# A change to a kernel

A Trainium2 kernel in Tile for eight cores. Each change is traced through the code before it is run; then its result is given, and at the end why.

## The inputs

From the reference program:

~~~python
kernel_name = 'mk_decoder_preln_d1_seqx_r4_b41b0b'
~~~

The reference program's inputs, by name, type and shape, before any split over the cores:

~~~text
x: bfloat16 [2, 512, 512]
ctx_2048: bfloat16 [2, 1024, 512]
L0_attn_Wq: bfloat16 [512, 512]
L0_attn_Wk: bfloat16 [512, 512]
L0_attn_Wv: bfloat16 [512, 512]
L0_attn_Wo: bfloat16 [512, 512]
L0_attn_gamma: bfloat16 [32]
L0_attn_beta: bfloat16 [32]
L0_xattn_Wq: bfloat16 [512, 512]
L0_xattn_bq: bfloat16 [512]
L0_xattn_Wkv: bfloat16 [512, 1024]
L0_xattn_bkv: bfloat16 [1024]
L0_xattn_Wp: bfloat16 [512, 512]
L0_xattn_bp: bfloat16 [512]
L0_ffn_gate_w: bfloat16 [8, 512]
L0_ffn_w1: bfloat16 [8, 352, 512]
L0_ffn_w2: bfloat16 [8, 352, 512]
L0_ffn_w3: bfloat16 [8, 512, 352]
L0_ffn_sw1: bfloat16 [704, 512]
L0_ffn_sw2: bfloat16 [704, 512]
L0_ffn_sw3: bfloat16 [512, 704]
~~~

## The kernel

This version passes the check below. Parts that the changes do not touch are left out, as marked.

~~~python
import math
import numpy as np
import ml_dtypes
import concourse.bass as bass
from concourse import mybir
F32 = mybir.dt.float32
# ... lines 7 to 12 stand in the diff
AX = mybir.AxisListType
ET = mybir.EngineType
GROUPS = [list(range(8))]
CORES = ("core_a", "core_b", "hbm")
LN255 = math.log(255.0)
QS = 1.0 / math.sqrt(32.0)
def input_shard_spec():
    return {
        "x": ("core_a", ("core_b", "hbm"), None),
        "ctx_2048": ("core_a", ("core_b", "hbm"), None),
        "L0_attn_Wq": (CORES, None),
        "L0_attn_Wk": (CORES, None),
        "L0_attn_Wv": (CORES, None),
        "L0_ffn_w1": (CORES, None, None),
        "L0_ffn_w2": (CORES, None, None),
        "L0_ffn_w3": (CORES, None, None),
    }
def _const_tables():
    p = np.arange(128)
    ident = np.eye(128)
    same = (p[:, None] // 32) == (p[None, :] // 32)
    cent = np.eye(128) - same / 32.0
    tri = (p[:, None] <= p[None, :]).astype(np.float64)
# ... lines 36 to 46 stand in the diff
    ctab, stab = _const_tables()
    cdram = nc.inline_tensor(ctab, name="ctab")
    sdram = nc.inline_tensor(stab, name="stab")
    def vcopy(out, in_):
        V.tensor_copy(out, in_)
    def scopy(out, in_):
        S.copy(out, in_)
    def exchange(cc, sem, out, in_, **pattern):
        inc = cc.remote_dma_broadcast_einops(out, in_, remote_sem=cc.sems[sem], **pattern)
        cc.wait_inc(cc.sems[sem], inc, acquire=[out])
    GATHER = dict(repeat="R p f -> S p R f")
    SWAP = dict(rearrange="R P S F -> S P R F")
    with (
        tc.sbuf_pool(name="w", bufs=1) as W,
        tc.sbuf_pool(name="wk", bufs=2) as K,
    ):
        lpool = tc.sbuf_pool(name="L", bufs=1)
        L = lpool.__enter__()
        xpool = tc.psum_pool(name="px", bufs=1)
        PX = xpool.__enter__()
        ppool = tc.psum_pool(name="p1", bufs=1)
        PS = ppool.__enter__()
        def pss(shape=(128, 2, 512), dt=F32):
            return PS.tile(list(shape), dt, name="s", tag="s", bufs=2)
        def psb(shape=(128, 512), dt=F32):
            return PS.tile(list(shape), dt, name="b", tag="b", bufs=3)
        def pst8():
            return psb((128, 8, 128), BF)
        def pso(shape=(128, 512)):
            return PX.tile(list(shape), F32, name="o", tag="o", bufs=1)
        def rstd(mv, n, name):
            rs = K.tile([128, n], F32, name=name, bufs=1)
            V.tensor_scalar(rs[:], mv, 1e-5, None, ALU.add)
            G.tensor_tensor(rs[:], rs[:], mhalf[:, 0:n], ALU.pow)
            return rs
        def ln_row(src, name):
            st = K.tile([128, 6], F32, name=name + "st", bufs=1)
            mv = K.tile([128, 2], F32, name=name + "mv", bufs=1)
            V.bn_stats(st[:], src)
            V.bn_aggr(mv[:], st[:])
            return mv, rstd(mv[:, 1:2], 1, name + "rs")
        def transpose4(src, name, copy, get):
            ps = get()
            for i in range(4):
                P.transpose(ps[:, i, :], src[:, i * 128 : (i + 1) * 128], ident)
            o = W.tile([128, 4, 128], BF, name=name)
            copy(o[:], ps[:, 0:4, :])
            return o
        xnA = L.tile([128, 8, 512], BF, name="xnA")
        vamall = W.tile([128, 8, 4], F32, name="vamall")
        KT = W.tile([128, 8, 4, 256], BF, name="KT", tag="KT")
        VA = W.tile([128, 8, 2, 512], BF, name="VA", tag="VA")
        oA = W.tile([128, 8, 64], BF, name="oA")
        man = tc.manual_schedule(engines={ET.PE, ET.DVE, ET.Activation, ET.Pool, ET.SP})
        man.__enter__()
        col = tc.collective(
            replica_groups=GROUPS,
            shared_outs=[xnA[:], vamall[:], KT[:], VA[:], oA[:]],
            sems=5,
        )
        cc = col.__enter__()
        gb = W.tile([32, 2], BF, name="gb")
        S.dma_start(out=gb[:, 0:1], in_=ins["L0_attn_gamma"][:].unsqueeze(1))
        S.dma_start(out=gb[:, 1:2], in_=ins["L0_attn_beta"][:].unsqueeze(1))
        xown = W.tile([128, 512], BF, name="xown")
        D.dma_start(out=xown[:], in_=ins["x"][0])
        cons = W.tile([128, 516], BF, name="cons")
        S.dma_start(out=cons[:], in_=cdram[:, :])
        ident, cent, rep, bo = cons[:, 0:128], cons[:, 128:256], cons[:, 256:384], cons[:, 384:388]
        tri = cons[:, 388:516]
        w64 = L.tile([64, 3, 512], BF, name="w64")
        for i, n in enumerate(("L0_attn_Wq", "L0_attn_Wk", "L0_attn_Wv")):
            D.dma_start(out=w64[:, i, :], in_=ins[n][:, :])
        brow = W.tile([1, 2048], BF, name="brow")
        S.dma_start(out=brow[:, 0:1024], in_=ins["L0_xattn_bkv"][:].unsqueeze(0))
        cx = L.tile([128, 2, 512], BF, name="cx")
        D.dma_start(out=cx[:], in_=ins["ctx_2048"][0].rearrange("(a p) c -> p a c", p=128))
        wkv = L.tile([128, 4, 1024], BF, name="wkv")
# ... lines 125 to 135 stand in the diff
        ones = W.tile([1, 256], BF, name="ones")
        G.memset(ones[:], 1.0)
        wact = K.tile([1, 1], F32, name="wact", bufs=1)
        S.activation(wact[:], mhalf[0:1, 0:1], AF.Exp)
        wz = W.tile([128, 512], BF, name="wz")
        V.memset(wz[:], 0.0)
        def keep_warm(n, get):
            pw = get()
            for _ in range(n):
                P.matmul(pw[:], wz[:, 0:128], wz[:], start=True, stop=True)
        keep_warm(8, psb)
        mv, rs = ln_row(xown[:], "l1")
        pb = psb()
        P.matmul(pb[:, 0:2], rep[0:32, :], gb[:], start=True, stop=True)
        gcol = W.tile([128, 2], F32, name="gcol")
        bcol = W.tile([128, 1], BF, name="bcol")
        scopy(gcol[:], pb[:, 0:2])
        scopy(bcol[:], pb[:, 1:2])
        xn = L.tile([128, 512], BF, name="xn")
        V.tensor_scalar(xn[:], xown[:], mv[:, 0:1], rs[:], ALU.subtract, ALU.mult)
        ps = psb((128, 4, 128), BF)
        for i in range(4):
            P.transpose(ps[:, i, :], xn[:, i * 128 : (i + 1) * 128], ident)
        xnS = L.tile([128, 512], BF, name="xnS")
        vcopy(xnS[:], ps[:].rearrange("p a b -> p (a b)"))
# ... lines 161 to 168 stand in the diff
            t = pool.tile([128, 4, n], BF, name=name)
            eng.dma_start(out=t[:], in_=ins[name][:, :].rearrange("(a p) c -> p a c", p=128))
# ... lines 171 to 198 stand in the diff
        for i in range(8):
            P.transpose(ps[:, i, :], cx[:, i % 2, (i // 2) * 128 : (i // 2 + 1) * 128], ident)
        scopy(cxT[:].rearrange("p a (t b) -> p (a t) b", t=2), ps[:])
        wT = L.tile([128, 3, 4, 64], BF, name="wT")
        ps = pss()
        psv = ps[:].rearrange("p a (m c o) -> p (a m) c o", m=2, c=4)
        for m in range(3):
            for c in range(4):
                P.matmul(psv[:, m, c, :], w64[:, m, c * 128 : (c + 1) * 128], (cent if m < 2 else ident)[0:64, 0:64], start=True, stop=True)
        scopy(wT[:], psv[:, 0:3, :, :])
        pb = psb()
        P.matmul(pb[:, 0:1], cent, bcol[:], start=True, stop=True)
        betac = W.tile([128, 1], F32, name="betac")
        scopy(betac[:], pb[:, 0:1])
        kq = L.tile([128, 2, 512], BF, name="kq")
        kqi = L.tile([128, 2, 512], I16, name="kqi")
        am = K.tile([128, 2, 16], F32, name="am", bufs=1)
        iv = K.tile([128, 2, 16], F32, name="iv", bufs=1)
        pks = []
        for c in range(2):
            pk = psb()
            pks.append(pk[:].rearrange("p (h d) -> p h d", d=32))
            P.matmul(pk[:], ones[:, 0:128], brow[:, 0:512], start=True, stop=False)
            for a in range(4):
                P.matmul(pk[:], cxT[:, a, c * 128 : (c + 1) * 128], wkv[:, a, 0:512], start=False, stop=a == 3)
            V.tensor_reduce(am[:, c, :], pks[c], AX.X, ALU.max, apply_absolute_value=True)
        V.tensor_scalar(am[:], am[:], 1.0 / 127.0, 1e-8, ALU.mult, ALU.max)
        V.reciprocal(iv[:], am[:])
        for c in range(2):
            V.tensor_tensor(kqi[:, c, :].rearrange("p (h d) -> p h d", d=32), pks[c], iv[:, c, :].unsqueeze(2).to_broadcast([128, 16, 32]), ALU.mult)
        G.tensor_tensor(
            kq[:].rearrange("p c (h d) -> p (c h) d", d=32),
            kqi[:].rearrange("p c (h d) -> p (c h) d", d=32),
            am[:].rearrange("p a b -> p (a b)").unsqueeze(2).to_broadcast([128, 32, 32]),
            ALU.mult,
        )
        ps = pss()
        for m in range(2):
            for c in range(4):
                for b in range(2):
                    P.matmul(ps[64 * b : 64 * b + 64, m, :], wT[:, m, c, :], xnA[:, 4 * b : 4 * b + 4, c * 128 : (c + 1) * 128], start=c == 0, stop=c == 3)
        qkT = L.tile([128, 2, 512], BF, name="qkT")
        sq = L.tile([128, 2, 512], BF, name="sq")
        S.activation(qkT[:, 0, :], ps[:, 0, :], AF.Identity, bias=betac[:], scale=1.0)
        V.tensor_scalar(qkT[:, 1, :], ps[:, 1, :], betac[:], None, ALU.add)
        pvv = pso()
        for blk in range(8):
            for c in range(4):
                P.matmul(pvv[:, blk * 64 : blk * 64 + 64], xnA[:, blk, c * 128 : (c + 1) * 128], wT[:, 2, c, :], start=c == 0, stop=c == 3)
        aT = [L.tile([128, 4, n], BF, name=f"aT{t}") for t, n in enumerate((512, 384, 384))]
        aTs = [aT[0][:], aT[1][:], aT[2][:, :, 0:256], aT[2][:, :, 256:384]]
        psc = {}
        def scores(k):
            psc[k] = (pss(), pss())
            for t, c in (((0, 0),), ((1, 0),), ((2, 0), (3, 256)))[k]:
                n = 512 - 128 * t
                for bh in (0, 2, 1, 3):
                    r = slice(32 * bh, 32 * bh + 32)
                    P.matmul(psc[k][bh // 2][:, bh % 2, c : c + n], qkT[r, 1, t * 128 : (t + 1) * 128], qkT[r, 0, t * 128 : 512], start=True, stop=True)
        def square(k, i):
            n = 512 if k == 0 else 384
            S.activation(aT[k][:, 2 * i : 2 * i + 2, :], psc[k][i][:, :, 0:n], AF.Square)
        def causal(t):
            m = aTs[t][:, :, 0:128]
            V.tensor_tensor(m, m, tri.unsqueeze(1).to_broadcast([128, 4, 128]), ALU.mult)
# ... lines 264 to 272 left out
        for m in range(2):
            V.tensor_tensor(sq[:, m, :], qkT[:, m, :], qkT[:, m, :], ALU.mult)
        pv = psb()
        for m in range(2):
            for t in range(4):
                P.matmul(pv[:, 16 * m + 4 * t : 16 * m + 4 * t + 4], sq[:, m, t * 128 : (t + 1) * 128], bo, start=True, stop=True)
        ve = L.tile([128, 2, 4, 4], F32, name="ve")
        V.tensor_scalar(ve[:].rearrange("p a b c -> p (a b c)"), pv[:, 0:32], 1e-5, None, ALU.add)
        rkv = L.tile([128, 4, 4], F32, name="rkv")
        V.reciprocal(rkv[:], ve[:, 1, :, :])
        den0 = L.tile([128, 2, 4, 2], F32, name="den0")
        for b in range(2):
            V.tensor_scalar(den0[:, b], ve[:, 0, :, 2 * b : 2 * b + 2], 32e-5, None, ALU.mult)
        vx = L.tile([128, 4, 4, 33], BF, name="vx")
        for b in range(2):
            V.tensor_tensor(
                vx[:, :, 2 * b : 2 * b + 2, 0:32],
                pvv[:, 256 * b : 256 * b + 256].rearrange("p (t h d) -> p t h d", t=4, h=2),
                rkv[:, :, 2 * b : 2 * b + 2].unsqueeze(3).to_broadcast([128, 4, 2, 32]),
                ALU.mult,
            )
        vcopy(vx[:, :, :, 32:33], rkv[:].unsqueeze(3))
        vam = W.tile([128, 4], F32, name="vam")
        vT = L.tile([128, 4, 256], F32, name="vT")
        pvTs = []
        def values(half):
            pvT = psb((128, 2, 256))
            pvTs.append(pvT)
            for a in range(2):
                j = 2 * half + a
                P.matmul(pvT[:, a, :], brow[:, 512 + j * 128 : 640 + j * 128], ones[:], start=True, stop=False)
                for c in range(4):
                    P.matmul(pvT[:, a, :], wkv[:, c, 512 + j * 128 : 640 + j * 128], cxT[:, c, :], start=False, stop=c == 3)
            V.tensor_reduce(vam[:, 2 * half : 2 * half + 2], pvT[:], AX.X, ALU.max, apply_absolute_value=True)
        values(0)
        scores(1)
        square(1, 0)
        square(1, 1)
        causal(0)
        values(1)
        exchange(cc, 1, vamall[:], vam[:], **GATHER)
        scores(2)
        square(2, 0)
        square(2, 1)
        for half in range(2):
            S.copy(vT[:, 2 * half : 2 * half + 2, :], pvTs[half][:])
        causal(1)
        causal(2)
        causal(3)
        pav = pss()
        for tq in range(4):
            weighted(tq)
        o1 = L.tile([128, 2, 4, 2, 32], BF, name="o1")
        pov = pav[:, :, 0:264].rearrange("p a (x d) -> p a x d", d=33)
        den = K.tile([128, 2, 8], F32, name="den", bufs=1)
        V.tensor_tensor(den[:], pov[:, :, :, 32], den0[:].rearrange("p a t h -> p a (t h)"), ALU.add)
        V.reciprocal(den[:], den[:])
        V.tensor_tensor(o1[:].rearrange("p b t h d -> p b (t h) d"), pov[:, :, :, 0:32], den[:].unsqueeze(3).to_broadcast([128, 2, 8, 32]), ALU.mult)
        exchange(cc, 4, oA[:], o1[:].rearrange("p b t h d -> p (b t) (h d)"), **SWAP)
        ksl = W.tile([128, 4, 256], BF, name="ksl")
        ps = pst8()
        for i in range(8):
            P.transpose(ps[:, i, :], kq[:, i % 2, (i // 2) * 128 : (i // 2 + 1) * 128], ident)
        scopy(ksl[:].rearrange("p a (t b) -> p (a t) b", t=2), ps[:])
        exchange(cc, 2, KT[:].rearrange("p r a b -> p r (a b)"), ksl[:].rearrange("p a b -> p (a b)"), **GATHER)
        vs = K.tile([128, 4], F32, name="vs", bufs=1)
        vi = K.tile([128, 4], F32, name="vi", bufs=1)
        V.tensor_reduce(vs[:], vamall[:].rearrange("p r j -> p j r"), AX.X, ALU.max)
        V.tensor_scalar(vs[:], vs[:], 1.0 / 127.0, 1e-8, ALU.mult, ALU.max)
        V.reciprocal(vi[:], vs[:])
        vqi = L.tile([128, 4, 256], I16, name="vqi")
        vq = L.tile([128, 4, 256], BF, name="vq")
        for j in range(4):
# ... lines 346 to 379 stand in the diff
        ps = pst8()
        for i in range(8):
            P.transpose(ps[:, i, :], vq[:, i % 4, bass.ds(i // 4, 128, step=2)], ident)
        scopy(vsl[:].rearrange("p c (j b) -> p (c j) b", j=4), ps[:])
        exchange(cc, 3, VA[:].rearrange("p r a b -> p r (a b)"), vsl[:].rearrange("p a b -> p (a b)"), **GATHER)
        col.__exit__(None, None, None)
        py = pso()
        P.matmul(py[:], ident, xown[:], start=True, stop=False)
        for j in range(4):
            P.matmul(py[:], o1T[:, j, :], woT[:, j, :], start=False, stop=j == 3)
        mv, rs = ln_row(py[:], "l2")
        x1 = W.tile([128, 512], F32, name="x1")
        ffn_w12(1, (scopy, scopy))
        scopy(x1[:], py[:])
        xn2 = W.tile([128, 512], BF, name="xn2")
        V.tensor_scalar(xn2[:], py[:], mv[:, 0:1], rs[:], ALU.subtract, ALU.mult)
        xn2T = transpose4(xn2[:], "xn2T", vcopy, pst8)
        pq = pso()
        P.matmul(pq[:], ones[:, 0:128], brow[:, 1024:1536], start=True, stop=False)
        for a in range(4):
            P.matmul(pq[:], xn2T[:, a, :], wq2[:, a, :], start=False, stop=a == 3)
        ffn_w3((scopy, scopy))
        pqv = pq[:].rearrange("p (h d) -> p h d", d=32)
        qam = K.tile([128, 16], F32, name="qam", bufs=1)
        qiv = K.tile([128, 16], F32, name="qiv", bufs=1)
        qqi = W.tile([128, 16, 32], I16, name="qqi")
        qn = W.tile([128, 16, 32], BF, name="qn")
        qzv = qz[:].rearrange("p (j g) q -> p j g q", g=4)
        V.tensor_reduce(qam[:], pqv, AX.X, ALU.max, apply_absolute_value=True)
        V.tensor_scalar(qam[:], qam[:], QS / 127.0, 1e-8, ALU.mult, ALU.max)
        V.reciprocal(qiv[:], qam[:])
        V.tensor_scalar(qiv[:], qiv[:], -QS, None, ALU.mult)
        def quantise(a, b, eng):
            V.tensor_tensor(qqi[:, a:b, :], pqv[:, a:b, :], qiv[:, a:b].unsqueeze(2).to_broadcast([128, b - a, 32]), ALU.mult)
            eng.tensor_tensor(qn[:, a:b, :], qqi[:, a:b, :], qam[:, a:b].unsqueeze(2).to_broadcast([128, b - a, 32]), ALU.mult)
        def spread(a, b, get):
            ps = get()
            for i in range(a // 4, b // 4):
                P.transpose(ps[:, i - a // 4, :], qn[:, 4 * i : 4 * i + 4, :].rearrange("p h d -> p (h d)"), ident)
            for g in range(4):
                r = slice(32 * g, 32 * g + 32)
                (vcopy if g < 2 else scopy)(qzv[r, a // 4 : b // 4, g, :], ps[r, 0 : (b - a) // 4, :])
        quantise(0, 4, V)
        spread(0, 4, pst8)
        quantise(4, 16, G)
        gT = W.tile([128, 4, 8], BF, name="gT")
        ps = pst8()
        for a in range(4):
            P.transpose(ps[:, a, 0:8], gwn[:, a * 128 : (a + 1) * 128], ident[0:8, 0:8])
        vcopy(gT[:], ps[:, 0:4, 0:8])
        ppool.__exit__(None, None, None)
# ... lines 431 to 444 stand in the diff
        PIECES = ((4, 2), (6, 2), (0, 4))
        SLOTS, FIRST = {2: 2, 4: 2}, 1
        sp, mn, es, rTs, pts, raws = {}, {}, {}, {}, {}, {}
        def st_S(h, x):
            if h > 15:
                return
            r0, n = PIECES[x]
            ps = PS.tile([128, n, 256], F32, name=f"S{n}", tag=f"S{n}", bufs=SLOTS[n])
            for u in range(n // 2):
                P.matmul(ps[:, 2 * u : 2 * u + 2, :], qz[:, h, :], KT[:, r0 + 2 * u : r0 + 2 * u + 2, h // 4, :], start=True, stop=True)
            sp[h, x] = ps
        def st_red(h, x):
            if h > 15:
                return
            prev = mn.get(h)
            mn[h] = K.tile([128, 1], F32, name="mn", bufs=8)
            junk = K.tile([128, PIECES[x][1] * 256], BF, name="junk", bufs=1)
            V.tensor_scalar(
                junk[:], sp[h, x][:].rearrange("p a b -> p (a b)"), LN255, 3.0e38 if prev is None else prev[:], ALU.add, ALU.min, accum_out=mn[h][:]
            )
        def st_exp(h, x):
            if h not in es:
                es[h] = K.tile([128, 8, 256], U8, name="e", bufs=3)
            r0, n = PIECES[x]
            S.activation(es[h][:, r0 : r0 + n, :].rearrange("p a b -> p (a b)"), sp[h, x][:].rearrange("p a b -> p (a b)"), AF.Exp, bias=mn[h][:], scale=-1.0, accum_out=acc[:, h, x : x + 1])
        def st_T(h, half):
            if h < 0:
                return
            pt = PS.tile([128, 4, 128], BF, name="t", tag="t", bufs=1)
            for i in range(4):
                P.transpose(pt[:, i, :], es[h][:, 4 * half + i, :].bitcast(BF), ident)
            pts[h, half] = pt
        def st_ev(h, half, copy):
            if h < 0:
                return
            raw = K.tile([128, 4, 128], U16, name="raw", bufs=3)
            copy(raw[:], pts[h, half][:].bitcast(U16))
            raws[h, half] = raw
        def st_un(h, half):
            if h < 0:
                return
            rT = K.tile([128, 4, 2, 128], BF, name="rT", bufs=3)
            G.tensor_copy(rT[:], raws[h, half][:].bitcast(U8).rearrange("p r (q b) -> p r b q", b=2))
            rTs[h, half] = rT
        def st_PV(h, half):
            if h < 0:
                return
            for i in range(8):
                P.matmul(po[:, h * 32 : h * 32 + 32], rTs[h, half][:, i // 2, i % 2, :], VA[:, 4 * half + i // 2, i % 2, h * 32 : h * 32 + 32], start=half == FIRST and i == 0, stop=half != FIRST and i == 7)
        for x in (2, 0, 1):
            st_S(0, x)
            st_red(0, x)
        st_S(1, 2)
        po = pso()
        for h in range(16):
            st_exp(h, 0)
            st_T(h - 1, 0)
            st_red(h + 1, 2)
            st_S(h + 1, 0)
            st_ev(h - 1, 0, vcopy)
            st_un(h - 1, 0)
            st_exp(h, 1)
            st_red(h + 1, 0)
            st_PV(h - 1, 1)
            st_S(h + 1, 1)
            st_T(h, 1)
            st_exp(h, 2)
            st_red(h + 1, 1)
            st_ev(h, 1, scopy)
            if h == 0:
                spread(4, 16, lambda: PS.tile([128, 4, 128], BF, name="t", tag="t", bufs=1))
            st_un(h, 1)
            st_S(h + 2, 2)
            st_PV(h - 1, 0)
        st_T(15, 0)
        st_ev(15, 0, vcopy)
        st_un(15, 0)
        st_PV(15, 1)
        st_PV(15, 0)
        rsum = K.tile([128, 16], F32, name="rsum", bufs=1)
        V.tensor_reduce(rsum[:], acc[:], AX.X, ALU.add)
        V.reciprocal(rsum[:], rsum[:])
        o2 = W.tile([128, 512], BF, name="o2")
        V.tensor_tensor(
            o2[:].rearrange("p (h d) -> p h d", d=32),
            po[:].rearrange("p (h d) -> p h d", d=32),
            rsum[:].unsqueeze(2).to_broadcast([128, 16, 32]),
            ALU.mult,
        )
        ppool.__exit__(None, None, None)
        xpool.__exit__(None, None, None)
        man.__exit__(None, None, None)
# ... lines 537 to 543 stand in the diff
            return PS.tile(list(shape), F32, name="o", tag="o", bufs=1)
        o2T = transpose4(o2[:], "o2T", vcopy, pst)
        py = pso()
        P.matmul(py[:], ones[:, 0:128], brow[:, 1536:2048], start=True, stop=False)
        for j in range(4):
            P.matmul(py[:], o2T[:, j, :], wp2[:, j, :], start=False, stop=j == 3)
        x2 = W.tile([128, 512], F32, name="x2")
        V.tensor_tensor(x2[:], py[:], x1[:], ALU.add)
        mv, rs = ln_row(x2[:], "l3")
        x3f = W.tile([128, 512], F32, name="x3f")
        xhl = W.tile([128, 2, 512], BF, name="xhl")
        V.tensor_scalar(xhl[:, 0, :], x2[:], mv[:, 0:1], rs[:], ALU.subtract, ALU.mult)
# ... lines 556 to 631 stand in the diff
~~~

## The check

Each version is built for the chip and then run in the instruction-level simulator with its race detector on. The run must end, and the outputs must be finite and agree with the reference within bounds. A version can fail by a data race, a semaphore race, a deadlock, NaN or inf, wrong values, a read of memory that it has not written, or a refusal by the build. The simulator fills memory that was never written with NaN and refuses most reads of bytes that still belong to an earlier tile. Tile gives a tile its slot at its first write; tiles of one tag take their slots in the order in which the code first writes them, while other ready work may be reordered; a deadlock over slots is found when the kernel is built. The race detector takes semaphore waits and drains, with what follows from them, as order. Queue order serves between TensorE's matmuls and transposes, except in the row-tile case below; on another engine it does not order a compute instruction's write after an earlier compute instruction's read, whatever the distance. It also counts as data races, when nothing orders them, two engines on one PSUM bank and 32-partition quadrant, reads included; two matmuls from different row tiles of one tiling mode into one bank and quadrant; and two Pool instructions in which different Q7 cores both read or both write the same 16 partitions, the cores being counted from each operand's start partition. A wait on an engine's compute instruction covers its earlier compute instructions. Most reads of SBUF or PSUM bytes last written under another tensor's name are refused, padding included.

## Change 1, to the kernel above

~~~diff
--- before.py
+++ after.py
@@ -7,6 +7,7 @@
 BF = mybir.dt.bfloat16
 U16 = mybir.dt.uint16
 U8 = mybir.dt.uint8
+I32 = mybir.dt.int32
 I16 = mybir.dt.int16
 AF = mybir.ActivationFunctionType
 ALU = mybir.AluOpType
@@ -36,11 +37,9 @@
     bo = ((p[:, None] // 32) == np.arange(4)[None, :]) / 32.0
     rep = np.zeros((128, 128))
     rep[:32] = np.arange(32)[:, None] == (p[None, :] % 32)
-    sel = np.zeros((8, 8, 128))
-    for e in range(8):
-        sel[e, e, :] = 1.0
+    slot = np.broadcast_to(np.arange(1, 129)[None, :], (128, 128))
     c = np.concatenate([ident, cent, rep, bo, tri], axis=1)
-    return c.astype(ml_dtypes.bfloat16), sel.reshape(8, 1024).astype(ml_dtypes.bfloat16)
+    return c.astype(ml_dtypes.bfloat16), slot.astype(ml_dtypes.bfloat16)
 def kernel(tc, ins, outs):
     nc = tc.nc
     V, S, P, G, D = nc.vector, nc.scalar, nc.tensor, nc.gpsimd, nc.sync
@@ -125,11 +124,12 @@
         wkvd = ins["L0_xattn_Wkv"][:, :].rearrange("(a p) c -> p a c", p=128)
         D.dma_start(out=wkv[:, :, 0:512], in_=wkvd[:, :, 0:512])
         pid = D.partition_id()
-        r32 = pid * 32
-        rx = (pid // 2) * 112 + 256
-        ch = (pid % 2) * 256
+        sh = (pid // 4) * 352
+        sc = (pid % 4) * 128
         mhalf = W.tile([128, 8], F32, name="mhalf")
         G.memset(mhalf[:], -0.5)
+        eul = W.tile([128, 8], F32, name="eul")
+        G.memset(eul[:], math.e)
         warm = W.tile([128, 1], F32, name="warm")
         G.tensor_tensor(warm[:], mhalf[:, 0:1], mhalf[:, 0:1], ALU.mult)
         G.tensor_tensor(warm[:], warm[:], mhalf[:, 0:1], ALU.pow)
@@ -161,8 +161,8 @@
         exchange(cc, 0, xnA[:], xnS[:], **GATHER)
         qz = W.tile([128, 16, 128], BF, name="qz")
         G.memset(qz[:], 0.0)
-        fsl = W.tile([128, 5312], BF, name="fsl")
-        G.memset(fsl[96:128, 5056:5312], 0.0)
+        fsl = W.tile([128, 5440], BF, name="fsl")
+        G.memset(fsl[96:128, 4800:5440], 0.0)
         gate = K.tile([1, 8], BF, name="gate", bufs=1)
         D.dma_start(out=gate[:], in_=xnS[0:1, 0:8])
         def load_w(name, n, eng, pool):
@@ -171,28 +171,24 @@
             return t
         D.dma_start(out=wkv[:, :, 512:1024], in_=wkvd[:, :, 512:1024])
         wo1n = load_w("L0_attn_Wo", 512, D, L)
-        wq2 = load_w("L0_xattn_Wq", 512, D, W)
+        wq2 = load_w("L0_xattn_Wq", 512, D, L)
         D.dma_start(out=brow[:, 1024:1536], in_=ins["L0_xattn_bq"][:].unsqueeze(0))
-        f1n = L.tile([128, 3, 512], BF, name="f1n")
-        f2n = L.tile([128, 3, 512], BF, name="f2n")
-        f3n = L.tile([128, 4, 384], BF, name="f3n")
-        f1x = L.tile([112, 256], BF, name="f1x")
-        f2x = L.tile([112, 256], BF, name="f2x")
-        f3x = L.tile([128, 2, 112], BF, name="f3x")
-        for t, tx, a, b in ((f1n, f1x, "L0_ffn_w1", "L0_ffn_sw1"), (f2n, f2x, "L0_ffn_w2", "L0_ffn_sw2")):
-            D.dma_start(out=t[:, 0:2, :], in_=ins[a][0, 0:256, :].rearrange("(a p) c -> p a c", p=128))
-            D.dma_start(out=t[0:96, 2, :], in_=ins[a][0, 256:352, :])
-            D.dma_start(out=t[96:128, 2, :], in_=ins[b][bass.ds(r32, 32), :])
-            D.dma_start(out=tx[:], in_=ins[b][bass.ds(rx, 112), bass.ds(ch, 256)])
-        D.dma_start(out=f3n[:, :, 0:352], in_=ins["L0_ffn_w3"][0].rearrange("(a p) c -> p a c", p=128))
-        D.dma_start(out=f3n[:, :, 352:384], in_=ins["L0_ffn_sw3"][:, bass.ds(r32, 32)].rearrange("(a p) c -> p a c", p=128))
-        D.dma_start(out=f3x[:], in_=ins["L0_ffn_sw3"][bass.ds(ch, 256), bass.ds(rx, 112)].rearrange("(a p) c -> p a c", p=128))
+        f1n = L.tile([128, 3, 640], BF, name="f1n")
+        f2n = L.tile([128, 3, 640], BF, name="f2n")
+        f3n = L.tile([128, 5, 352], BF, name="f3n")
+        for t, a, b in ((f1n, "L0_ffn_w1", "L0_ffn_sw1"), (f2n, "L0_ffn_w2", "L0_ffn_sw2")):
+            D.dma_start(out=t[:, 0:2, 0:512], in_=ins[a][0, 0:256, :].rearrange("(a p) c -> p a c", p=128))
+            D.dma_start(out=t[0:96, 2, 0:512], in_=ins[a][0, 256:352, :])
+            D.dma_start(out=t[:, 0:2, 512:640], in_=ins[b][bass.ds(sh, 256), bass.ds(sc, 128)].rearrange("(a p) c -> p a c", p=128))
+            D.dma_start(out=t[0:96, 2, 512:640], in_=ins[b][bass.ds(sh + 256, 96), bass.ds(sc, 128)])
+        D.dma_start(out=f3n[:, 0:4, :], in_=ins["L0_ffn_w3"][0].rearrange("(a p) c -> p a c", p=128))
+        D.dma_start(out=f3n[:, 4, :], in_=ins["L0_ffn_sw3"][bass.ds(sc, 128), bass.ds(sh, 352)])
         wp2 = load_w("L0_xattn_Wp", 512, D, W)
         D.dma_start(out=brow[:, 1536:2048], in_=ins["L0_xattn_bp"][:].unsqueeze(0))
         gwn = W.tile([8, 512], BF, name="gwn")
         D.dma_start(out=gwn[:], in_=ins["L0_ffn_gate_w"][:, :])
-        sel = W.tile([8, 8, 128], BF, name="sel")
-        D.dma_start(out=sel[:].rearrange("p a b -> p (a b)"), in_=sdram[:, :])
+        slot = W.tile([128, 128], BF, name="slot")
+        D.dma_start(out=slot[:], in_=sdram[:, :])
         V.tensor_scalar(w64[:, 0:2, :], w64[:, 0:2, :], gcol[0:64, 0:1], None, ALU.mult)
         cxT = L.tile([128, 4, 256], BF, name="cxT")
         ps = pst8()
@@ -346,34 +342,36 @@
             V.tensor_scalar(vqi[:, j, :], vT[:, j, :], vi[:, j : j + 1], None, ALU.mult)
         for j in range(4):
             V.tensor_scalar(vq[:, j, :], vqi[:, j, :], vs[:, j : j + 1], None, ALU.mult)
-        woT = W.tile([128, 4, 512], BF, name="woT")
+        woT = L.tile([128, 4, 512], BF, name="woT")
         for half in range(2):
             ps = pst8()
             for i in range(8):
                 P.transpose(ps[:, i, :], wo1n[:, i % 4, (2 * half + i // 4) * 128 : (2 * half + i // 4 + 1) * 128], ident)
             scopy(woT[:, 2 * half : 2 * half + 2, :].rearrange("p a (t b) -> p (a t) b", t=4), ps[:])
+        ROWS = (128, 128, 96)
         def ffn_w12(m, copies):
-            src, srx = ((f1n, f1x), (f2n, f2x))[m]
+            src, o = (f1n, f2n)[m], 1760 * m
             for half in range(2):
-                ps = pst8()
-                for i in range(6):
-                    P.transpose(ps[:, i, :], src[:, i % 3, (2 * half + i // 3) * 128 : (2 * half + i // 3 + 1) * 128], ident)
-                P.transpose(ps[:, 6, 0:112], srx[:, half * 128 : (half + 1) * 128], ident[0:112, 0:112])
-                o = 1760 * m + 768 * half
-                copies[half](fsl[:, o : o + 768], ps[:, 0:6, :].rearrange("p a b -> p (a b)"))
-                o = 1760 * m + 1536 + 112 * half
-                copies[half](fsl[:, o : o + 112], ps[:, 6, 0:112])
+                ps = psb((128, 1024), BF)
+                n = 0
+                for a, i in [(2 * half + a, i) for a in range(2) for i in range(3)] + ([(4, 0)], [(4, 1), (4, 2)])[half]:
+                    w = ROWS[i]
+                    P.transpose(ps[:, n : n + w], src[0:w, i, a * 128 : (a + 1) * 128], ident[0:w, 0:w])
+                    n += w
+                copies[half](fsl[:, o : o + n], ps[:, 0:n])
+                o += n
         def ffn_w3(copies):
-            for half in range(2):
-                ps = pst8()
-                for i in range(6):
-                    j = 6 * half + i
-                    P.transpose(ps[:, i, :], f3n[:, j % 4, (j // 4) * 128 : (j // 4 + 1) * 128], ident)
-                P.transpose(ps[0:112, 6, :], f3x[:, half, :], ident)
-                o = 3520 + 768 * half
-                copies[half](fsl[:, o : o + 768], ps[:, 0:6, :].rearrange("p a b -> p (a b)"))
-                o = 5056 + 128 * half
-                copies[half](fsl[0:112, o : o + 128], ps[0:112, 6, :])
+            ps = psb((128, 1024), BF)
+            for j in range(8):
+                P.transpose(ps[:, j * 128 : (j + 1) * 128], f3n[:, j % 4, (j // 4) * 128 : (j // 4 + 1) * 128], ident)
+            copies[0](fsl[:, 3520:4544], ps[:])
+            ps = psb((128, 1024), BF)
+            for j in range(2):
+                P.transpose(ps[:, j * 128 : (j + 1) * 128], f3n[:, 4, j * 128 : (j + 1) * 128], ident)
+            for j in range(5):
+                P.transpose(ps[0:96, 256 + j * 128 : 384 + j * 128], f3n[:, j, 256:352], ident)
+            copies[1](fsl[:, 4544:4800], ps[:, 0:256])
+            copies[1](fsl[0:96, 4800:5440], ps[0:96, 256:896])
         ffn_w12(0, (scopy, scopy))
         o1T = transpose4(oA[:].rearrange("p a b -> p (a b)"), "o1T", vcopy, pst8)
         vsl = W.tile([128, 2, 512], BF, name="vsl")
@@ -431,14 +429,22 @@
         lpool.__exit__(None, None, None)
         fpool = tc.sbuf_pool(name="F", bufs=1)
         F = fpool.__enter__()
-        FA = F.tile([128, 8, 5312], BF, name="FA")
+        FA = F.tile([128, 8, 5440], BF, name="FA")
         with tc.collective(replica_groups=GROUPS, shared_outs=[FA[:]], sems=1) as cc:
             exchange(cc, 0, FA[:], fsl[:], **GATHER)
-        w12 = FA[:, :, 0:3520].rearrange("p r (m x) -> p r m x", m=2)
-        w12m = w12[:, :, :, 0:1536].rearrange("p r m (c i) -> p r m c i", c=4)
-        w12x = w12[:, :, :, 1536:1760].rearrange("p r m (c i) -> p r m c i", c=2)
-        w3m = FA[:, :, 3520:5056].rearrange("p r (i c) -> p r i c", i=3)
-        w3x = FA[0:112, :, 5056:5312]
+        W12OFF = (0, 352, 832, 1184)
+        def w12(e, m, a, i):
+            o = 1760 * m + W12OFF[a] + 128 * i
+            return FA[:, e, o : o + 128]
+        def w12s(g, m, a, i):
+            o = 1760 * m + (704, 1536, 1664)[i]
+            return FA[:, 4 * g + a, o : o + ROWS[i]]
+        def w3(e, i, a, b):
+            o = 3520 + 512 * i if i < 2 else 4800
+            return FA[0 : ROWS[i], e, o + a : o + b]
+        def w3s(g, i, a, b):
+            o = 4544 + 128 * i if i < 2 else 5312
+            return FA[0 : ROWS[i], 4 * g + a // 128 : 4 * g + b // 128, o : o + 128]
         ppool = tc.psum_pool(name="p2", bufs=1)
         PS = ppool.__enter__()
         acc = W.tile([128, 16, 3], F32, name="acc")
@@ -537,7 +543,7 @@
         ppool = tc.psum_pool(name="p3", bufs=1)
         PS = ppool.__enter__()
         def pss(shape=(128, 2, 512), dt=F32):
-            return PS.tile(list(shape), dt, name="s", tag="s", bufs=3)
+            return PS.tile(list(shape), dt, name="s", tag="s", bufs=2)
         def pst(shape=(128, 8, 128), dt=BF):
             return PS.tile(list(shape), dt, name="t", tag="t", bufs=1)
         def pso(shape=(128, 512)):
@@ -556,76 +562,140 @@
         V.tensor_scalar(x3f[:], x2[:], mv[:, 0:1], rs[:], ALU.subtract, ALU.mult)
         V.tensor_tensor(xhl[:, 1, :], x3f[:], xhl[:, 0, :], ALU.subtract)
         x3T = transpose4(xhl[:, 0, :], "x3T", vcopy, pst)
-        x3L = transpose4(xhl[:, 1, :], "x3L", scopy, pst)
-        pg = pso()
-        for i in range(8):
-            P.matmul(pg[:, 0:8], (x3T if i < 4 else x3L)[:, i % 4, :], gT[:, i % 4, :], start=i == 0, stop=i == 7)
-        m8 = K.tile([128, 8], F32, name="m8", bufs=1)
-        V.max(m8[:], pg[:, 0:8])
-        nm = K.tile([128, 1], F32, name="nm", bufs=1)
-        V.tensor_scalar(nm[:], m8[:, 0:1], -1.0, None, ALU.mult)
-        pe = K.tile([128, 8], F32, name="pe", bufs=1)
-        psm = K.tile([128, 1], F32, name="psm", bufs=1)
-        S.activation(pe[:], pg[:, 0:8], AF.Exp, bias=nm[:], scale=1.0, accum_out=psm[:])
-        V.reciprocal(psm[:], psm[:])
-        comb = K.tile([128, 8], F32, name="comb", bufs=1)
-        combh = K.tile([128, 8], BF, name="combh", bufs=1)
-        V.tensor_scalar(comb[:], pg[:, 0:8], m8[:, 1:2], psm[:], ALU.is_ge, ALU.mult)
-        V.tensor_tensor(combh[:], comb[:], pe[:], ALU.mult)
-        ps = pst()
-        P.transpose(ps[0:8, 0, :], combh[:], ident)
-        combT = K.tile([8, 128], BF, name="combT", bufs=1)
-        vcopy(combT[:], ps[0:8, 0, :])
-        combB = K.tile([128, 8, 128], BF, name="combB", bufs=1)
-        for half in range(2):
-            pcb = PS.tile([128, 4, 128], F32, name="t", tag="t", bufs=1)
-            for i in range(4):
-                P.matmul(pcb[:, i, :], sel[:, 4 * half + i, :], combT[:], start=True, stop=True)
-            scopy(combB[:, 4 * half : 4 * half + 4, :], pcb[:])
-        hs = {}
-        def ffn_h(e):
+        def shared_h(g, ph, m):
+            for i in range(3):
+                for a in range(4):
+                    P.matmul(ph[0 : ROWS[i], m, i * 128 : (i + 1) * 128], w12s(g, m, a, i), x3T[:, a, :], start=a == 0, stop=a == 3)
+        def gated(ph, name):
+            sl = K.tile([128, 3, 128], BF, name="sl", bufs=2)
+            hT = W.tile([128, 3, 128], BF, name=name)
+            for r, c in ((128, slice(0, 2)), (96, slice(2, 3))):
+                S.activation(sl[0:r, c, :], ph[0:r, 0, 0:384].rearrange("p (i t) -> p i t", i=3)[:, c, :], AF.Silu)
+                V.tensor_tensor(hT[0:r, c, :], sl[0:r, c, :], ph[0:r, 1, 0:384].rearrange("p (i t) -> p i t", i=3)[:, c, :], ALU.mult)
+            return hT
+        def route():
+            x3L = transpose4(xhl[:, 1, :], "x3L", scopy, pst)
+            pg = pso()
+            for i in range(8):
+                P.matmul(pg[:, 0:8], (x3T if i < 4 else x3L)[:, i % 4, :], gT[:, i % 4, :], start=i == 0, stop=i == 7)
+            return pg
+        def choose(pg):
+            m8 = K.tile([128, 8], F32, name="m8", bufs=1)
+            V.max(m8[:], pg[:, 0:8])
+            mask = K.tile([128, 8], BF, name="mask", bufs=1)
+            V.tensor_scalar(mask[:], pg[:, 0:8], m8[:, 1:2], None, ALU.is_ge)
+            lg = K.tile([128, 8], F32, name="lg", bufs=1)
+            V.tensor_scalar(lg[:], pg[:, 0:8], m8[:, 0:1], None, ALU.subtract)
+            return mask, lg
+        def place(mask):
+            pp = pst((128, 8), F32)
+            P.matmul(pp[:], tri, mask[:], start=True, stop=True)
+            posm = K.tile([128, 8], BF, name="posm", bufs=1)
+            V.tensor_tensor(posm[:], pp[:], mask[:], ALU.mult)
+            pc = pst((1, 8), F32)
+            P.matmul(pc[:], tri[:, 127:128], mask[:], start=True, stop=True)
+            cnt = K.tile([1, 1], I32, name="cnt", bufs=1)
+            V.tensor_reduce(cnt[:], pc[:], AX.X, ALU.max)
+            return posm, cnt
+        def weigh(mask, lg):
+            pe = K.tile([128, 8], F32, name="pe", bufs=1)
+            psm = K.tile([128, 1], F32, name="psm", bufs=1)
+            G.tensor_tensor(pe[:], eul[:], lg[:], ALU.pow)
+            V.tensor_reduce(psm[:], pe[:], AX.X, ALU.add)
+            V.reciprocal(psm[:], psm[:])
+            combh = K.tile([128, 8], BF, name="combh", bufs=1)
+            V.scalar_tensor_tensor(combh[:], pe[:], psm[:], mask[:], ALU.mult, ALU.mult)
+            return combh
+        def dispatch(k, posm):
+            oh = K.tile([128, 8, 64], BF, name="oh", bufs=2)
+            V.tensor_tensor(
+                oh[:], slot[:, 64 * k : 64 * k + 64].unsqueeze(1).to_broadcast([128, 8, 64]), posm[:].unsqueeze(2).to_broadcast([128, 8, 64]), ALU.is_equal
+            )
+            xg = W.tile([128, 4, 4, 128], BF, name="xg")
+            for p in range(4):
+                px = PS.tile([128, 4, 128], F32, name="u", tag="u", bufs=2)
+                for a in range(4):
+                    P.matmul(px[:, a, :], xhl[:, 0, a * 128 : (a + 1) * 128], oh[:, 2 * p : 2 * p + 2, :], start=True, stop=True)
+                (vcopy if p % 2 == 0 else scopy)(xg[:, p, :, :], px[:])
+            return oh, xg
+        def returns(oh, combh):
+            ohc = K.tile([128, 8, 64], BF, name="ohc", bufs=1)
+            V.tensor_tensor(ohc[:], oh[:], combh[:].unsqueeze(2).to_broadcast([128, 8, 64]), ALU.mult)
+            ps = pst((128, 4, 128))
+            for p in range(4):
+                P.transpose(ps[:, p, :], ohc[:, 2 * p : 2 * p + 2, :].rearrange("p e s -> p (e s)"), ident)
+            ohT = W.tile([128, 4, 128], BF, name="ohT")
+            vcopy(ohT[:], ps[:])
+            return ohT
+        def expert_h(p, xg):
             ph = pss([128, 2, 512])
+            phv = ph[:, :, 0:384].rearrange("p m (i e s) -> p m i e s", i=3, e=2)
             for m in range(2):
-                for ic in range(3):
-                    for cc in range(4):
-                        P.matmul(ph[:, m, ic * 128 : (ic + 1) * 128], w12m[:, e, m, cc, ic * 128 : (ic + 1) * 128], x3T[:, cc, :], start=cc == 0, stop=cc == 3)
-            sl = K.tile([128, 384], BF, name="sl", bufs=2)
-            S.activation(sl[:], ph[:, 0, 0:384], AF.Silu)
-            hT = W.tile([128, 3, 128], BF, name=f"hT{e}")
-            V.tensor_tensor(hT[:].rearrange("p a b -> p (a b)"), sl[:], ph[:, 1, 0:384], ALU.mult)
-            V.tensor_tensor(hT[:, 0:2, :], hT[:, 0:2, :], combB[:, e, :].unsqueeze(1).to_broadcast([128, 2, 128]), ALU.mult)
-            V.tensor_tensor(hT[0:96, 2, :], hT[0:96, 2, :], combB[0:96, e, :], ALU.mult)
-            hs[e] = hT
-        def ffn_hx():
-            ph = pss([128, 2, 512])
-            for m in range(2):
-                for p in range(4):
-                    for cc in range(4):
-                        P.matmul(ph[0:112, m, p * 128 : (p + 1) * 128], w12x[:, 2 * p + cc // 2, m, cc % 2, :], x3T[:, cc, :], start=cc == 0, stop=cc == 3)
-            sl = K.tile([112, 512], BF, name="slx", bufs=1)
-            S.activation(sl[:], ph[0:112, 0, :], AF.Silu)
-            hT = W.tile([112, 4, 128], BF, name="hTx")
-            V.tensor_tensor(hT[:].rearrange("p a b -> p (a b)"), sl[:], ph[0:112, 1, :], ALU.mult)
-            hs["x"] = hT
+                for i in range(3):
+                    for e in range(2):
+                        for a in range(4):
+                            P.matmul(phv[:, m, i, e, :], w12(2 * p + e, m, a, i), xg[:, p, a, 64 * e : 64 * e + 64], start=a == 0, stop=a == 3)
+            return gated(ph, f"hT{p}")
+        def expert_y(p, hT, ranges):
+            yS = W.tile([128, 512], BF, name=f"yS{p}")
+            for j, (a, b) in enumerate(ranges):
+                pu = PS.tile([128, b - a], F32, name="u", tag="u", bufs=2)
+                for i in range(3):
+                    for e in range(2):
+                        P.matmul(pu[64 * e : 64 * e + 64, :], hT[0 : ROWS[i], i, 64 * e : 64 * e + 64], w3(2 * p + e, i, a, b), start=i == 0, stop=i == 2)
+                (scopy if (p + j) % 2 == 0 else vcopy)(yS[:, a:b], pu[:])
+            return yS
+        HALVES = ((0, 256), (256, 512))
         oA2, oB2 = (W.tile([128, 8, 256], BF, name=f"oall{c}", tag=("KT", "VA")[c]) for c in range(2))
         x3 = W.tile([128, 2, 256], BF, name="x3")
-        def ffn_y(c):
-            py = pso((128, 256)) if c == 0 else PS.tile([128, 256], F32, name="t", tag="t", bufs=1)
-            for p in range(4):
-                P.matmul(py[:], hs["x"][:, p, :], w3x[:, 2 * p + c, :], start=p == 0, stop=False)
-            for e in range(8):
-                for ic in range(3):
-                    P.matmul(py[:], hs[e][:, ic, :], w3m[:, e, ic, c * 256 : (c + 1) * 256], start=False, stop=e == 7 and ic == 2)
-            V.tensor_tensor(x3[:, c, :], py[:], x2[:, c * 256 : (c + 1) * 256], ALU.add)
-            o = (oA2, oB2)[c]
-            exchange(cc, c, o[:], x3[:, c, :], **GATHER)
-            D.dma_start(out=outs[0][:, :, c * 256 : (c + 1) * 256].rearrange("b (t p) c -> p (b t) c", p=128), in_=o[:])
         with tc.manual_schedule(engines={ET.PE}):
-            ffn_hx()
-            for e in range(8):
-                ffn_h(e)
+            ph = [pss((128, 2, 512)) for _ in range(2)]
+            shared_h(0, ph[0], 0)
+            pg = route()
+            shared_h(0, ph[0], 1)
+            mask, lg = choose(pg)
+            shared_h(1, ph[1], 0)
+            posm, cnt = place(mask)
+            shared_h(1, ph[1], 1)
+            combh = weigh(mask, lg)
+            hsh = [gated(ph[g], f"hs{g}") for g in range(2)]
+            oh, xg = dispatch(0, posm)
+            hT = [expert_h(0, xg), expert_h(1, xg)]
+            ohT = returns(oh, combh)
+            py = [pso((128, 256)), pst((128, 256), F32)]
+            for c, (a, b) in enumerate(HALVES):
+                for g in range(2):
+                    for i in range(3):
+                        P.matmul(py[c][:], hsh[g][0 : ROWS[i], i, :], w3s(g, i, a, b), start=g == 0 and i == 0, stop=False)
+            ys = [expert_y(0, hT[0], ((0, 512),))]
+            hT.append(expert_h(2, xg))
+            ys.append(expert_y(1, hT[1], ((0, 512),)))
+            hT.append(expert_h(3, xg))
+            ys.append(expert_y(2, hT[2], ((0, 512),)))
+            def back(p, c):
+                a, b = HALVES[c]
+                P.matmul(py[c][:], ohT[:, p, :], ys[p][:, a:b], start=False, stop=p == 3)
+            for p in range(2):
+                for c in range(2):
+                    back(p, c)
+            ys.append(expert_y(3, hT[3], HALVES))
+            over = nc.values_load(cnt[0:1, 0:1], min_val=0, max_val=128)
+            with tc.If(over > 64):
+                oh2, xg2 = dispatch(1, posm)
+                ohT2 = returns(oh2, combh)
+                for p in range(4):
+                    y2 = expert_y(p, expert_h(p, xg2), ((0, 512),))
+                    pu = PS.tile([128, 512], F32, name="u", tag="u", bufs=2)
+                    P.matmul(pu[:], ohT2[:, p, :], y2[:], start=True, stop=True)
+                    V.tensor_tensor(x2[:], x2[:], pu[:], ALU.add)
+            for c in range(2):
+                back(2, c)
             with tc.collective(replica_groups=GROUPS, shared_outs=[oA2[:], oB2[:]], sems=2) as cc:
-                ffn_y(0)
-                ffn_y(1)
+                for c, (a, b) in enumerate(HALVES):
+                    back(3, c)
+                    V.tensor_tensor(x3[:, c, :], py[c][:], x2[:, a:b], ALU.add)
+                    o = (oA2, oB2)[c]
+                    exchange(cc, c, o[:], x3[:, c, :], **GATHER)
+                    D.dma_start(out=outs[0][:, :, a:b].rearrange("b (t p) c -> p (b t) c", p=128), in_=o[:])
         ppool.__exit__(None, None, None)
         fpool.__exit__(None, None, None)
~~~

### Trace

1. The hunks in order.
- Dtypes: `I32` is new.
- Tables: `sel` gives way to `slot`, a [128,128] table of 1..128.
- Head: `sh`, `sc` replace `r32`, `rx`, `ch`; `eul` is filled with e by Pool.
- `fsl` grows to 5440 columns; the zeroed corner is now 4800:5440 on partitions 96..127.
- Loads: `wq2` moves to pool L; `f1n`, `f2n`, `f3n` absorb the shared pieces; `slot` is loaded.
- `woT` moves to L; `ffn_w12` and `ffn_w3` repack with tag b.
- `FA` grows to 5440; accessors `w12`, `w12s`, `w3`, `w3s` are new.
- Pool p3: tag s drops from 3 buffers to 2.
- Tail: dense experts become 64-slot dispatch, with tags s, t, o and a new u (2 buffers), plus a `tc.If(over > 64)` overflow block.

2. Do the packed offsets agree with the accessors? In `ffn_w12`, half 0 writes a=0 at 0 (128+128+96 = 352), a=1 at 352, then (4,0) at 704, so n = 832. Half 1 starts at 832: a=2 at 832, a=3 at 1184, then (4,1) at 1536 and (4,2) at 1664, ending at 1760. `W12OFF = (0, 352, 832, 1184)` and `(704, 1536, 1664)` match. With m=1 the end is 3520. `ffn_w3` writes 3520:4544 (i=0 and i=1, 512 each), 4544:4800 (shared), then 4800:5440 on 96 rows. `w3` reads 4800+a for i=2, and `w3s` reads 5312 = 4800+4·128. Agreement throughout. Partitions 96..127 of the last block are sent by the exchange and are covered by the memset.

3. Are the shared slices in bounds? For pid 7, `sh` = 352 and `sc` = 384; `sh + 256` to +96 ends at 704, `sc`+128 at 512. Core 4g+a carries `sh` block g and `sc` block a, which is what `w12s` indexes with `4 * g + a` and `w3s` with `4 * g + a // 128 : 4 * g + b // 128`. Unwritten bytes of `f1n` (rows 96..127 of i=2) are not read, since the transposes take `src[0:w, i, ...]`.

4. Do the tiles moved to L outlive their reads? `wq2` is read by `pq`, `woT` by `py`, and the `f*n` by `ffn_w12` and `ffn_w3`, all issued before `lpool.__exit__`. This closes by placement.

5. Bank count of p3: s is [128,2,512] F32, 2 banks × 2 = 4; t 1; o 1; u 2 × 1 = 2. The sum is 8 of 8, so the pool fits, and no bank is spare.

6. Dispatch arithmetic. `P.matmul(pp[:], tri, mask[:])` is an inclusive prefix count, 1..128, zeroed by the mask. `slot` starts at 1, so an unselected 0 matches no slot. `px[:, a, :]` holds (e, s) in 128 columns, and `xg[:, p, a, 64 * e : ...]` reads them so. All values up to 128 are exact in bf16.

7. Accumulation flags. In `expert_y`, e=0 and e=1 interleave in one bank, but their outputs are partitions 0..63 and 64..127. The Trainium skill's PSUM page says that groups in different quadrants of one bank are independent. `py[c]` starts once, at g=0, i=0, over its whole bank, and `back` adds with `start=False`. The sums are sound.

8. Tag t, one buffer, by first write. The order is x3T's transpose, x3L's transpose in `route`, `pp`, `pc`, and `returns(oh, combh)`'s `ps`. Each is fully read before the next: `pp` by the `posm` product, `pc` by the `cnt` reduction, `ps` by `vcopy(ohT[:], ps[:])`. Next comes `py = [pso((128, 256)), pst((128, 256), F32)]`, whose second member takes the t slot at its first shared matmul.

9. How long does `py[1]` hold that slot? It is written by the shared matmuls, by `back(0, 1)` and `back(1, 1)`, then after the If by `back(2, 1)` and `back(3, 1)`, and it is read last in `V.tensor_tensor(x3[:, c, :], py[c][:], x2[:, a:b], ALU.add)` with c = 1. Its release follows all of those.

10. Does anything want tag t between? The If body calls `ohT2 = returns(oh2, combh)`, and `returns` allocates `ps = pst((128, 4, 128))`. In p3 `pst` is `PS.tile(..., name="t", tag="t", bufs=1)`. The first transpose into this `ps` needs the only t slot, still owned by `py[1]`. That slot frees only after `back(3, 1)` and the V add, which follow the If in the code. PE is under `manual_schedule(engines={ET.PE})`, so the code order of TensorE is kept, and the If is scheduled as one unit, so its transposes cannot move behind `back(3, 1)`. The transpose waits for a release that lies behind the transpose itself: a cycle.

11. Could the branch being skipped at run time save it? The If body is traced and given slots at build whatever `over` turns out to be. The slot demand is thus unconditional, and the cycle is met at build.

12. The same pattern in SBUF. `returns` writes `W.tile(..., name="ohT")` in pool W with bufs=1, while the first `ohT` is still read by `back(2, c)` and `back(3, c)` after the If. `expert_y` inside the If writes `yS2` and `yS3` while `ys[2]` and `ys[3]` await the same `back` calls. If the name serves as the tag, these are further cycles. The explicit `tag="t"` does not depend on that.

13. Remaining places. `xg` and `hT0`..`hT3` are last read before the If, by `expert_h(3, xg)` and `expert_y(3, ...)`, so their second tiles get slots. Tag u in the If alternates 2 buffers: `px` is copied out, and `pu` is read by V or S before reuse. Pool touches only SBUF (`eul`, `lg`, `pe`), which is legal for it. `V.scalar_tensor_tensor` takes SBUF operands, all from partition 0. `cnt` is int32 written from a PSUM count, at most 128. None of these is a clear refusal at tracing; how the builder treats `values_load` is not shown.

14. Weighing: the layout, counts and flags hold. The t-slot cycle between `returns` in the If and the live `py[1]` is certain on every schedule and arises at build, before any simulated run. The forecast is a deadlock over slots.

Verdict before the run: it deadlocks (chance of passing: 4 in 100).

### Result

The version deadlocked.

~~~text
concourse.bass_interp.DeadlockException: Deadlock detected!
Tile t_2039 (needed by I-2009, BassTileConditionalBlock from kernel.py::683) is waiting for a slot of tag 't' (without tag= or offset=, a tile's tag is its name) of pool 'p3' (bufs=1); all of that tag's slots are held by t_1824.
If the tiles on a line above must be live at the same time, raise bufs= for their tag or give some of them another tag.
Core 0, ins I-2314, InstMatmult from kernel.py::677 deadlocked waiting for instruction I-2009, BassTileConditionalBlock from kernel.py::683 to start in instruction I-2314
Core 0, ins I-2315, InstMatmult from kernel.py::677 deadlocked waiting for instruction I-2314, InstMatmult from kernel.py::677 to start in instruction I-2315
Core 0, ins I-2318, InstMatmult from kernel.py::677 deadlocked waiting for instruction I-2315, InstMatmult from kernel.py::677 to start in instruction I-2318
Core 0, ins I-2319, InstTensorTensor from kernel.py::696 deadlocked waiting for instruction I-2318, InstMatmult from kernel.py::677 to complete in instruction I-2319
Core 0, ins I-2319, InstTensorTensor from kernel.py::696 deadlocked waiting for instruction I-2313, InstTensorTensor from kernel.py::690 to complete in instruction I-2319
Core 0, ins I-2320, InstRemoteDMABroadcastHostgenTriggerAnt from kernel.py::54 deadlocked waiting for instruction I-2319, InstTensorTensor from kernel.py::696 to complete in instruction I-2320
Core 0, ins I-2321, InstRemoteWaitInc from kernel.py::55 deadlocked waiting for instruction I-2320, InstRemoteDMABroadcastHostgenTriggerAnt from kernel.py::54 to complete in instruction I-2321
Core 0, ins I-2322, InstDMACopy from kernel.py::699 deadlocked waiting for instruction I-2321, InstRemoteWaitInc from kernel.py::55 to complete in instruction I-2322
Core 0, ins I-2323, InstMatmult from concourse/ke
~~~

## Trying a fix

Steps 9 and 10 found this: t_2039, needed by conditional block I-2009, is the `ps` of `returns(oh2, combh)`, and t_1824 holds the only slot of tag t in p3 as `py[1]`. Step 12's `ohT`, `yS2` and `yS3` cycles are real too, since the message makes the name the tag. Finishing `back` and draining `py` into `x2` before the If frees all four without space.

~~~diff
--- before.py
+++ after.py
@@ -680,4 +680,8 @@
                     back(p, c)
             ys.append(expert_y(3, hT[3], HALVES))
+            for c, (a, b) in enumerate(HALVES):
+                back(2, c)
+                back(3, c)
+                V.tensor_tensor(x2[:, a:b], py[c][:], x2[:, a:b], ALU.add)
             over = nc.values_load(cnt[0:1, 0:1], min_val=0, max_val=128)
             with tc.If(over > 64):
@@ -689,10 +693,7 @@
                     P.matmul(pu[:], ohT2[:, p, :], y2[:], start=True, stop=True)
                     V.tensor_tensor(x2[:], x2[:], pu[:], ALU.add)
-            for c in range(2):
-                back(2, c)
             with tc.collective(replica_groups=GROUPS, shared_outs=[oA2[:], oB2[:]], sems=2) as cc:
                 for c, (a, b) in enumerate(HALVES):
-                    back(3, c)
-                    V.tensor_tensor(x3[:, c, :], py[c][:], x2[:, a:b], ALU.add)
+                    vcopy(x3[:, c, :], x2[:, a:b])
                     o = (oA2, oB2)[c]
                     exchange(cc, c, o[:], x3[:, c, :], **GATHER)
~~~

Before the If, all reads of `py[1]`, `ohT`, `yS2` and `yS3` are now issued, so their slots can be released to the block. No tile is added and p3 stays at 8 banks. The fp32 sum still gains the overflow part in `x2` and is rounded once, into `x3`. The remaining risk is a fault the deadlock hid: a race or a simulator refusal around `values_load`, the If or the new dispatch. That keeps the odds moderate. Chance of passing: 70 in 100.

The patched version was refused by the build.

~~~text
(TensorTensor: I-269)Source Kernel "test_kernel:timed_kernel"File "kernel.py",line 225 [INTERNAL_ERROR] [NCC_IBIR766] Instruction I-269 (TensorTensor) cannot run on engine Pool: the Pool engine does not support a mixed int/float TensorTensor (in0=int16, in1=float32). This is an instruction-specific engine requirement. Please check if the opcode is allowed to run on this engine with this exact instruction configuration. - Please open a support ticket at https:/issues/new. You may also be able to obtain more information using the 'XLA_IR_DEBUG' and 'XLA_HLO_DEBUG' environment variables.
~~~

### A second try, on top of the first

The first try's fault is gone: the slots resolve, and a build refusal that the deadlock hid now shows. I-269, TensorTensor at kernel.py line 225, cannot run on Pool with in0=int16 and in1=float32. With the diff's offsets, line 225 is the `G.tensor_tensor` that writes `kq` from `kqi`, an I16 tile, and `am`, an F32 tile. Change 1 did not touch that call; the patched build refuses it all the same. `quantise(4, 16, G)` has the same slip: it runs `eng.tensor_tensor` on `qqi`, I16, and `qam`, F32. A repair has to keep both products off Pool. VectorE already takes this mix in `quantise(0, 4, V)`, so moving both calls there needs no cast, no tile and no change of rounding to integers.

~~~diff
--- before.py
+++ after.py
@@ -223,5 +223,5 @@
         for c in range(2):
             V.tensor_tensor(kqi[:, c, :].rearrange("p (h d) -> p h d", d=32), pks[c], iv[:, c, :].unsqueeze(2).to_broadcast([128, 16, 32]), ALU.mult)
-        G.tensor_tensor(
+        V.tensor_tensor(
             kq[:].rearrange("p c (h d) -> p (c h) d", d=32),
             kqi[:].rearrange("p c (h d) -> p (c h) d", d=32),
@@ -420,5 +420,5 @@
         quantise(0, 4, V)
         spread(0, 4, pst8)
-        quantise(4, 16, G)
+        quantise(4, 16, V)
         gT = W.tile([128, 4, 8], BF, name="gT")
         ps = pst8()
~~~

No printed Pool TensorTensor mixes int16 with float32 after this; the rest of the printed ones are all float32. Both products read SBUF tiles that VectorE wrote earlier in its own code order, and TensorE uses the results later, so no slot cycle arises. A similar call in the left-out lines, another build refusal, or a race in the new tail could still show, since only the first refusal is printed. Chance of passing: 72 in 100.

The patched version passed the check.

The run confirms the patched version as a whole in the simulator; it was not run on a chip. The patch cures the fault for the check: the held tiles are finished before the If. It gives up `back(2, c)` and `back(3, c)` coming after the If, and Pool's share of both products. The `quantise` hunk was not tested alone. "A repair has to keep both products off Pool" is false: the message refuses the dtype mix, so converting the int16 operand first is another way.

## Why change 1 failed

The deciding rule comes from the first run's message: a conditional block cannot start while a tile inside it needs a slot of a tag whose slots are all held by tiles outside the block, and a tile held across the block keeps its own. Before the change the tail had no If, and each tile of tag t was read out before the next was written, so one buffer was enough.

The second fault has its own rule, from the second message: the build refused this Pool TensorTensor, which mixes an int16 and a float32 input. VectorE is not bound by it, as the passing run shows. Both Pool calls with that mix stand in the kernel above as well, which is stated to pass; the printed runs do not explain that difference.

On a chip. The build stops while the instructions are being ordered, so no program exists and nothing reaches a chip.

The trace in hindsight. The forecast was right, and for the real cause. Step 10 decided it, with step 9 for how long `py[1]` holds the slot and step 11 for the build-time demand. Step 8's list leaves out the transpose for `o2T`, which takes the t slot first and is copied out before that of x3T.

Step 12's further cycles, over `ohT`, `yS2` and `yS3`, were not tested by themselves, and the first message names only tag t. That message does state that a tile without `tag=` or `offset=` has its name as tag, which settles the step's "if". The patched version reads all three out before the If. Step 13 left `values_load` open; the patched version keeps it and passes. The trace did not look at the int16 operands of the Pool calls, which stand outside the change's lines.

To carry over. When a tile is allocated inside a `tc.If`, directly or by a helper, check for its tag, or its name where neither `tag=` nor `offset=` is given, whether tiles held across the block already fill the slots; the demand arises at build even if the branch would be skipped.
